# A change to a kernel

A Trainium2 kernel in Tile. Each change is traced through the code before it is run; then its result is given, and at the end why.

## The inputs

From the reference program:

~~~python
kernel_name = 'mk_sandwich_d1_jaxref_r4_25b501'
~~~

The reference program's inputs, by name, type and shape:

~~~text
L0_attn_hidden_states: float32 [16, 512, 256]
L0_attn_Wq: float32 [256, 256]
L0_attn_bq: float32 [256]
L0_attn_Wk: float32 [256, 256]
L0_attn_bk: float32 [256]
L0_attn_Wv: float32 [256, 256]
L0_attn_bv: float32 [256]
L0_ffn_ln_gamma: float32 [256]
L0_ffn_ln_beta: float32 [256]
L0_ffn_abel_w: float32 [256, 256]
L0_ffn_abel_b: float32 [256]
L0_ffn_moe_gate_w: float32 [256, 8]
L0_ffn_moe_gate_b: float32 [8]
L0_ffn_ew1: float32 [8, 256, 512]
L0_ffn_eb1: float32 [8, 512]
L0_ffn_ew2: float32 [8, 512, 256]
L0_ffn_eb2: float32 [8, 256]
L0_ffn_gens: float32 [3, 256, 256]
L0_ffn_gc_w: float32 [512, 1]
L0_ffn_gc_b: float32 [1]
~~~

## The kernel

This version passes the check below. Parts that the changes do not touch are left out, as marked.

~~~python
from contextlib import ExitStack
import concourse.bass as bass
import concourse.tile as tile
from concourse import bass_isa, mybir
from concourse._compat import with_exitstack
# ... lines 6 to 11 stand in the diff
PSUM = bass.MemoryType.PSUM
P = 128
B, S, D = 16, 512, 256
# ... lines 15 to 20 stand in the diff
HALVINGS = 2
MOST_HALVINGS = 100
BIG = 2.0**96
FAR = 2.0**80
ORDER = [1, 2, 0, 7, 3, 4, 5, 6]
MEET = [[(0, 320)], [(0, 512)], [(64, 448)], [(128, 256), (320, 512)]]
MET = [sum(hi - lo for lo, hi in runs) for runs in MEET]
RUNS = [(0, 0, 1, 2), (1, 0, 0, 1), (1, 64, 7, 1), (2, 0, 3, 2), (3, 0, 5, 2)]
@with_exitstack
# ... lines 30 to 53 stand in the diff
        ga = rp.tile([P, NROT, 2, D], F32, name="ga")
        nc.sync.dma_start(ga, a["gens"].rearrange("g (k p) c -> p g k c", p=P))
        gt = rp.tile([P, NROT, 2, D], F32, name="gt")
# ... lines 57 to 64 stand in the diff
            nc.vector.tensor_copy(eye[:, k, k * P : (k + 1) * P], ident)
        rows = rp.tile([P, NROT, 2], F32, name="rows")
        nc.vector.tensor_reduce(rows, ga, AX.X, ALU.add, apply_absolute_value=True)
        rowmax = rp.tile([P, NROT], F32, name="rowmax")
        nc.vector.tensor_reduce(rowmax, rows, AX.X, ALU.max)
        norm = rp.tile([P, NROT], F32, name="norm")
        nc.gpsimd.partition_all_reduce(norm, rowmax, P, bass_isa.ReduceOp.max)
        expo = rp.tile([P, NROT], I32, name="expo")
        nc.vector.tensor_scalar(
            expo, norm.bitcast(I32), 23, None, ALU.logical_shift_right
        )
        more = rp.tile([P, NROT], I32, name="more")
        nc.vector.tensor_scalar(more, expo, -126.0 - HALVINGS, 0.0, ALU.add, ALU.max)
        nc.vector.tensor_scalar(more, more, float(MOST_HALVINGS), None, ALU.min)
        nc.vector.tensor_scalar(expo, more, -1.0, 127.0 - HALVINGS, ALU.mult, ALU.add)
        scale = rp.tile([P, NROT], I32, name="scale")
        nc.vector.tensor_scalar(scale, expo, 23, None, ALU.logical_shift_left)
        scale = scale.bitcast(F32)
        xx = rp.tile([P, NROT, 2, D], F32, name="xx")
        xt = rp.tile([P, NROT, 2, D], F32, name="xt")
        def product(ps, lhs_t, rhs):
            for m in range(2):
                for k in range(2):
                    nc.tensor.matmul(
                        ps[:, m, :],
                        lhs_t[:, k, m * P : (m + 1) * P],
                        rhs[:, k, :],
                        start=k == 0,
                        stop=k == 1,
                    )
        for g in range(NROT):
            nc.vector.tensor_scalar(ga[:, g], ga[:, g], scale[:, g : g + 1], None, ALU.mult)
            nc.vector.tensor_scalar(gt[:, g], gt[:, g], scale[:, g : g + 1], None, ALU.mult)
            nc.vector.scalar_tensor_tensor(
                xx[:, g], ga[:, g], 1.0 / TAYLOR, eye, ALU.mult, ALU.add
            )
        for n in range(TAYLOR - 1, 0, -1):
            for g in range(NROT):
                ps = rps.tile([P, 2, D], F32, tag="a", name="horner")
                product(ps, gt[:, g], xx[:, g])
                nc.vector.scalar_tensor_tensor(
                    xx[:, g], ps, 1.0 / n, eye, ALU.mult, ALU.add
                )
        for g in range(NROT):
            ps = rps.tile([P, 2, D], F32, tag="b", name="flip")
            for k in range(2):
                for m in range(2):
                    nc.tensor.transpose(
                        ps[:, m, k * P : (k + 1) * P], xx[:, g, k, m * P : (m + 1) * P], ident
                    )
            nc.vector.tensor_copy(xt[:, g], ps)
        def square(g):
            ps = rps.tile([P, 2, D], F32, tag="a", name="sq")
            product(ps, xt[:, g], xx[:, g])
            ps_t = rps.tile([P, 2, D], F32, tag="b", name="sq_t")
            product(ps_t, xx[:, g], xt[:, g])
            nc.vector.tensor_copy(xx[:, g], ps)
            nc.scalar.copy(xt[:, g], ps_t)
        for _ in range(HALVINGS):
            for g in range(NROT):
                square(g)
        for g in range(NROT):
            times = nc.values_load(more[0:1, g : g + 1], min_val=0, max_val=MOST_HALVINGS)
            with tc.For_i(0, times, 1):
                square(g)
        ps = rps.tile([P, 2, D], F32, tag="a", name="r12")
        product(ps, xt[:, 1], xx[:, 2])
        nc.vector.tensor_copy(xx[:, 1], ps)
        ps = rps.tile([P, 2, D], F32, tag="a", name="r012")
        product(ps, xt[:, 0], xx[:, 1])
        nc.vector.tensor_copy(rot, ps)
# ... lines 136 to 142 stand in the diff
            st = pool.tile([P, 6], F32, tag="st", name="st")
            nc.vector.bn_stats(st, src(c))
            nc.vector.bn_aggr(mv[:, c, :], st)
        rs = pool.tile([P, 4], F32, tag="rs", name="rs")
        nc.vector.tensor_scalar(rs[:, :n], mv[:, :n, 1], EPS, None, ALU.add)
        nc.gpsimd.tensor_tensor(rs[:, :n], rs[:, :n], neghalf[:, :n], ALU.pow)
        return mv, rs
    def normed(dst, src, mv, rs, c):
        nc.vector.tensor_scalar(
            dst, src, mv[:, c, 0:1], rs[:, c : c + 1], ALU.subtract, ALU.mult
        )
    def flipped(pool, src, k):
        ps = pool.tile([P, 4, P], F32, tag="m", name="flip")
        for c in range(4):
            nc.tensor.transpose(ps[:, c, :], src[:, c, k * P : (k + 1) * P], ident)
        return ps.rearrange("p c t -> p (c t)")
    def met(c):
        at = 0
        for lo, hi in MEET[c]:
            yield slice(lo, hi), slice(at, at + hi - lo)
            at += hi - lo
    def attention(lowered):
        att = ctx.enter_context(ExitStack())
# ... lines 166 to 175 stand in the diff
            nc.scalar.dma_start(t, a[name].rearrange("(k p) c -> p k c", p=P))
            return t
        def const(name, shape, src):
            t = one.tile(shape, F32, name=name)
            nc.scalar.dma_start(t, src)
            return t
        wq, wk, wv = weight("wq", NG * P), weight("wk", NG * P), weight("wv", D)
        bq, bk = const("bq", [P, NG], a["bq"]), const("bk", [P, NG], a["bk"])
        bv = const("bv", [P, D], a["bv"].partition_broadcast(P))
        row_q, row_k = const("row_q", [P, S], a["row_q"]), const("row_k", [P, S], a["row_k"])
        vals = []
        for i in range(2):
            v = one.tile([P, 4, H, 32], F32, name=f"vals{i}")
            nc.gpsimd.memset(v, 0.0)
            nc.gpsimd.memset(v[:, :, :, HD : HD + 1], 1.0)
            vals.append(v)
        tops = []
        for i in range(3 if lowered else 0):
            t = one.tile([P, 4, P], F32, name=f"tops{i}")
            nc.gpsimd.memset(t, 0.0)
# ... lines 196 to 207 stand in the diff
            for i, (kept, w, bias, row) in enumerate(((qs, wq, bq, row_q), (ks, wk, bk, row_k))):
                for g in range(NG):
                    ps = ps_m.tile([P, S], F32, tag="m", name="proj")
                    for k in range(2):
                        nc.tensor.matmul(
                            ps,
                            w[:, k, g * P : (g + 1) * P],
                            ht[:, k, :],
                            start=k == 0,
                            stop=k == 1,
                        )
                    t = qk.tile([P, S], F32, tag="qk"[i], name="qk")
                    own = bias[:, g : g + 1]
                    if i == 1 and not lowered:
                        first = small.tile([P, 1], F32, name="first")
                        nc.vector.tensor_tensor(first, ps[:, 0:1], own, ALU.add)
                        nc.vector.tensor_tensor(first, own, first, ALU.subtract)
                        own = first
                    nc.vector.scalar_tensor_tensor(t, ps, own, row, ALU.add, ALU.add)
                    kept[b, g] = t
            for c in range(4):
                ps = ps_m.tile([P, D], F32, tag="m", name="projv")
                for k in range(2):
                    nc.tensor.matmul(
                        ps,
                        ht[:, k, c * P : (c + 1) * P],
                        wv[:, k, :],
                        start=k == 0,
                        stop=k == 1,
                    )
                nc.vector.tensor_tensor(
                    vals[b % 2][:, c, :, 0:HD],
                    ps.rearrange("p (h d) -> p h d", d=HD),
                    bv.rearrange("p (h d) -> p h d", d=HD),
                    ALU.add,
                )
        def largest(b, g):
            q, k = qs[b, g], ks[b, g]
            top = tops[(b * NG + g) % 3]
            for c in range(4):
                for two_heads in range(2):
                    ps = ps_s.tile([P, 2, S], F32, tag="s", name="score")
# ... lines 250 to 260 left out
                    nc.vector.tensor_reduce(
                        top[:, c, at : at + 33 : 32], ps[:, :, : MET[c]], AX.X, ALU.max
                    )
            nc.vector.tensor_tensor(q, q, flipped(ps_m, top, 0), ALU.add)
        def attend(b, g):
            q, k, v = qs[b, g], ks[b, g], vals[b % 2]
            po = ps_o.tile([P, S], F32, tag="o", name="att")
            order = (1, 2, 0, 3)
            def scores(c):
                got = []
                for two_heads in range(2):
                    ps = ps_s.tile([P, 2, S], F32, tag="s", name="score")
# ... lines 273 to 282 left out
                    pr = pp.tile([P, 2, S], F32, tag="p", name="prob")
                    nc.scalar.activation(
                        pr[:, :, : MET[c]], ps[:, :, : MET[c]], AF.Exp, scale=HD**-0.5
                    )
                    got.append(pr)
# ... lines 288 to 293 left out
                            v[:, c, 4 * g + t, :],
                            got[t // 2][:, t % 2, at],
                            start=c == order[0],
                            stop=c == order[-1] and at.stop == MET[c],
                        )
            before = None
            for c in order:
                got = scores(c)
                if before is not None:
                    weigh(*before)
                before = (c, got)
            weigh(*before)
            if g == 0:
                outs[b] = two.tile([P, NG, S], F32, tag="outs", name="outs")
            nc.scalar.copy(outs[b][:, g, :], po)
            del qs[b, g], ks[b, g]
        def close(b):
            o = outs.pop(b)
            ctxs = two.tile([P, 4, D], F32, name="ctxs")
            for c in range(4):
                ps = ps_m.tile([P, H, 32], F32, tag="m", name="back")
                for g in range(NG):
                    nc.tensor.transpose(
                        ps[:, 4 * g : 4 * g + 4, :].rearrange("p t d -> p (t d)"),
                        o[:, g, c * P : (c + 1) * P],
                        ident,
                    )
                rec = (
                    small.tile([P, H], F32, name="rec") if lowered else sums[:, 4 * b + c, :]
                )
                nc.vector.reciprocal(rec, ps[:, :, HD])
                nc.vector.tensor_tensor(
                    ctxs[:, c, :].rearrange("p (h d) -> p h d", d=HD),
                    ps[:, :, 0:HD],
                    rec.unsqueeze(2).to_broadcast([P, H, HD]),
                    ALU.mult,
                )
# ... lines 331 to 350 stand in the diff
            nc.vector.tensor_scalar(fine, flat, 1 / FAR, None, ALU.is_ge)
            nc.vector.scalar_tensor_tensor(fine, flat, FAR, fine, ALU.is_le, ALU.mult)
            least = one.tile([P, 1], F32, name="least")
            nc.vector.tensor_reduce(least, fine, AX.X, ALU.min)
            nc.vector.tensor_scalar(least, least, 0.5, None, ALU.is_lt)
            most = one.tile([P, 1], F32, name="most")
            nc.gpsimd.partition_all_reduce(most, least, P, bass_isa.ReduceOp.max)
            nc.vector.tensor_copy(left, most)
        att.close()
# ... lines 360 to 398 stand in the diff
                        nc.tensor.matmul(
                            ps[:, j, :],
                            w2t[:, k, m * P : (m + 1) * P],
                            rot[:, k, :],
# ... lines 403 to 565 stand in the diff
    t = f["L0_attn_hidden_states"].dtype
    def heads_apart(w):
        w = w.reshape(*w.shape[:-1], NG, 4, HD)
        wide = np.zeros((*w.shape[:-1], 32), t)
        wide[..., :HD] = w
        return wide.reshape(*w.shape[:-3], NG * P)
    block = np.repeat(ORDER, BLK)
    row_q, row_k = np.zeros((4, 32, S), t), np.zeros((4, 32, S), t)
    row_k[:, HD] = -1.0
    for n in range(8):
        meets = {0, 7, n} | ({n - 1, n + 1} & set(range(8)))
        met = np.isin(block, list(range(8) if n in (0, 7) else meets))
        row_q[:, HD + 1 + n] = block == n
        row_k[:, HD + 1 + n] = np.where(met, 0.0, -BIG)
    lower = np.broadcast_to(np.tril(np.ones((E, E), t), -1).reshape(-1), (P, 4, E * E))
    def cols(v):
        return v.reshape(-1, P).T
    got = {
        "x": f["L0_attn_hidden_states"],
        "wq": heads_apart(f["L0_attn_Wq"].T),
        "wk": heads_apart(f["L0_attn_Wk"].T),
        "wv": f["L0_attn_Wv"].T,
        "bq": cols(heads_apart(f["L0_attn_bq"])),
        "bk": cols(heads_apart(f["L0_attn_bk"])),
        "bv": f["L0_attn_bv"],
        "row_q": row_q.reshape(P, S),
        "row_k": row_k.reshape(P, S),
        "gamma": cols(f["L0_ffn_ln_gamma"]),
# ... lines 594 to 601 stand in the diff
        "gens_t": f["L0_ffn_gens"].transpose(0, 2, 1),
        "gcw": f["L0_ffn_gc_w"].reshape(-1),
        "gcb": f["L0_ffn_gc_b"],
        "lower": lower,
    }
    return {n: np.ascontiguousarray(v) for n, v in got.items()}
def kernel(**inputs):
    import concourse.bacc as bacc
    from concourse.bass_utils import run_bass_kernel_spmd
    nc = bacc.Bacc("TRN2", target_bir_lowering=False, num_devices=1)
    arrays, args = {}, {}
    for name, v in _laid_out(inputs).items():
        arrays[f"in_{name}"] = v
        args[name] = nc.dram_tensor(
            f"in_{name}", v.shape, mybir.dt.from_np(v.dtype), kind="ExternalInput"
        ).ap()
    out = nc.dram_tensor("out_x", (B, S, D), F32, kind="ExternalOutput").ap()
    with tile.TileContext(nc) as tc:
        kernel_body(tc, args, out)
    return run_bass_kernel_spmd(nc, [arrays], core_ids=[0]).results[0]["out_x"]
~~~

## The check

Each version is built for the chip and then run in the instruction-level simulator with its race detector on. The run must end, and the outputs must be finite and agree with the reference within bounds. A version can fail by a data race, a semaphore race, a deadlock, NaN or inf, wrong values, a read of memory that it has not written, or a refusal by the build. The simulator fills memory that was never written with NaN and refuses most reads of bytes that still belong to an earlier tile. Tile gives a tile its slot at its first write; tiles of one tag take their slots in the order in which the code first writes them, while other ready work may be reordered; a deadlock over slots is found when the kernel is built.

## Change 1, to the kernel above

~~~diff
--- before.py
+++ after.py
@@ -6,6 +6,7 @@
 from concourse.masks import make_identity
 F32 = mybir.dt.float32
 I32 = mybir.dt.int32
+BF16 = mybir.dt.bfloat16
 AF = mybir.ActivationFunctionType
 ALU = mybir.AluOpType
 AX = mybir.AxisListType
@@ -15,6 +16,10 @@
 H, HD, BLK = 16, 16, 64
 NG = H // 4
 E, HID = 8, 512
+G = 256
+PAGES = 2 * B * S // G + E - 1
+ROW = D + 4
+NOWHERE = 1 << 20
 NROT = 3
 EPS = 1e-5
 TAYLOR = 12
@@ -30,24 +35,25 @@
 def kernel_body(ctx: ExitStack, tc: tile.TileContext, a: dict, out: bass.AP):
     nc = tc.nc
     x = a["x"]
+    ENG = mybir.EngineType
     keep = ctx.enter_context(tc.tile_pool(name="keep", bufs=1))
     ident = keep.tile([P, P], F32, name="ident")
     make_identity(nc, ident)
     neghalf = keep.tile([P, 4], F32, name="neghalf")
     nc.gpsimd.memset(neghalf, -0.5)
-    def loaded(name, shape, src, engine=None):
-        t = keep.tile(shape, F32, name=name)
-        (engine or nc.scalar).dma_start(t, src)
-        return t
-    def place(b, store=False):
+    rot = keep.tile([P, 2, D], F32, name="rot")
+    left = keep.tile([P, 1], I32, name="left")
+    dram = ctx.enter_context(tc.tile_pool(name="dram", bufs=1, space=bass.MemoryType.DRAM))
+    slots_d = dram.tile([PAGES * G, ROW], F32, name="slots_d")
+    made_d = dram.tile([2 * B * S, D], F32, name="made_d")
+    x1_d = dram.tile([B, P, 4, D], F32, name="x1_d")
+    lin_d = dram.tile([B, P, 4, D], F32, name="lin_d")
+    eb2r_d = dram.tile([E, D], F32, name="eb2r_d")
+    def place(b, t, store=False):
         for c, p0, blk, n in RUNS:
-            here = xall[p0 : p0 + n * BLK, 4 * b + c, :]
+            here = t[p0 : p0 + n * BLK, c, :]
             there = (out if store else x)[b, blk * BLK : (blk + n) * BLK, :]
             nc.sync.dma_start(*((there, here) if store else (here, there)))
-    xall = keep.tile([P, 4 * B, D], F32, name="xall")
-    rot = keep.tile([P, 2, D], F32, name="rot")
-    eb2r = keep.tile([E, D], F32, name="eb2r")
-    left = keep.tile([P, 1], I32, name="left")
     with tc.tile_pool(name="rots", bufs=1) as rp, tc.tile_pool(
         name="rotps", bufs=2, space=PSUM
     ) as rps:
@@ -57,8 +63,6 @@
         nc.scalar.dma_start(gt, a["gens_t"].rearrange("g (k p) c -> p g k c", p=P))
         eb2t = rp.tile([P, 2, E], F32, name="eb2t")
         nc.scalar.dma_start(eb2t, a["eb2_t"].rearrange("(k p) e -> p k e", p=P))
-        for b in range(B):
-            place(b)
         eye = rp.tile([P, 2, D], F32, name="eye")
         nc.vector.memset(eye, 0.0)
         for k in range(2):
@@ -136,7 +140,9 @@
         ps = rps.tile([E, D], F32, tag="b", name="eb2ps")
         for k in range(2):
             nc.tensor.matmul(ps, eb2t[:, k, :], rot[:, k, :], start=k == 0, stop=k == 1)
+        eb2r = rp.tile([E, D], F32, name="eb2r")
         nc.vector.tensor_copy(eb2r, ps)
+        nc.sync.dma_start(eb2r_d, eb2r)
     def norms(pool, src, n):
         mv = pool.tile([P, 4, 2], F32, tag="mv", name="mv")
         for c in range(n):
@@ -166,10 +172,12 @@
         one = att.enter_context(tc.tile_pool(name="one", bufs=1))
         two = att.enter_context(tc.tile_pool(name="two", bufs=2))
         small = att.enter_context(tc.tile_pool(name="small", bufs=6))
+        xp = att.enter_context(tc.tile_pool(name="xp", bufs=4))
         qk = att.enter_context(tc.tile_pool(name="qk", bufs=6))
+        rt = att.enter_context(tc.tile_pool(name="route", bufs=2))
         pp = att.enter_context(tc.tile_pool(name="probs", bufs=6))
         ps_s = att.enter_context(tc.tile_pool(name="ps_s", bufs=2, space=PSUM))
-        ps_o = att.enter_context(tc.tile_pool(name="ps_o", bufs=1, space=PSUM))
+        ps_o = att.enter_context(tc.tile_pool(name="ps_o", bufs=2, space=PSUM))
         ps_m = att.enter_context(tc.tile_pool(name="ps_m", bufs=2, space=PSUM))
         def weight(name, cols):
             t = one.tile([P, 2, cols], F32, name=name)
@@ -196,12 +204,15 @@
             tops.append(t)
         if not lowered:
             sums = one.tile([P, B * 4, H], F32, name="sums")
-        qs, ks, outs = {}, {}, {}
+        qs, ks, outs, xs = {}, {}, {}, {}
+        def load(b):
+            xs[b] = xp.tile([P, 4, D], F32, name="x")
+            place(b, xs[b])
         def project(b):
-            mv, rs = norms(small, lambda c: xall[:, 4 * b + c, :], 4)
-            h = two.tile([P, 4, D], F32, name="h")
-            for c in range(4):
-                normed(h[:, c, :], xall[:, 4 * b + c, :], mv, rs, c)
+            mv, rs = norms(small, lambda c: xs[b][:, c, :], 4)
+            h = one.tile([P, 4, D], F32, name="h")
+            for c in range(4):
+                normed(h[:, c, :], xs[b][:, c, :], mv, rs, c)
             ht = two.tile([P, 2, S], F32, name="ht")
             for k in range(2):
                 nc.scalar.copy(ht[:, k, :], flipped(ps_m, h, k))
@@ -331,20 +342,219 @@
             mv, rs = norms(small, lambda c: ctxs[:, c, :], 4)
             for c in range(4):
                 normed(ctxs[:, c, :], ctxs[:, c, :], mv, rs, c)
-            here = xall[:, 4 * b : 4 * b + 4, :]
-            nc.gpsimd.tensor_tensor(here, here, ctxs, ALU.add)
+            nc.gpsimd.tensor_tensor(xs[b], xs[b], ctxs, ALU.add)
+            nc.sync.dma_start(x1_d[b], xs[b])
+        gamma, beta = const("gamma", [P, 2], a["gamma"]), const("beta", [P, 2], a["beta"])
+        wa = const("wa", [P, 2, D + E], a["wa"].rearrange("(k p) c -> p k c", p=P))
+        ba = const("ba", [P, D + E], a["ba"].partition_broadcast(P))
+        lower = const("lower", [P, 4, E * E], a["lower"])
+        under = lower[:, 0, :].rearrange("p (e f) -> p e f", e=E)
+        before = one.tile([P, 2, P], BF16, name="before")
+        nc.gpsimd.memset(before, 1.0)
+        nc.gpsimd.affine_select(
+            before[:, 0, :], before[:, 0, :], [[1, P]], ALU.is_gt, 0.0, channel_multiplier=-1
+        )
+        number = one.tile([P, 2, 4, E], F32, name="number")
+        nc.gpsimd.iota(
+            number,
+            [[0, 8], [1, E]],
+            channel_multiplier=0,
+            allow_small_or_imprecise_dtypes=True,
+        )
+        empty = one.tile([P, ROW], F32, name="empty")
+        nc.gpsimd.memset(empty, 0.0)
+        nc.gpsimd.memset(empty.bitcast(I32)[:, D : D + 1], NOWHERE)
+        nc.scalar.dma_start(
+            slots_d.rearrange("(n p) c -> p n c", p=P),
+            empty.unsqueeze(1).to_broadcast([P, PAGES * G // P, ROW]),
+        )
+        count = one.tile([P, 5, E], F32, name="count")
+        nc.vector.memset(count[:, 4, :], 0.0)
+        filled = one.tile([P, E], F32, name="filled")
+        nc.vector.memset(filled, 0.0)
+        behind = one.tile([P, E], F32, name="behind")
+        nc.vector.memset(behind, 0.0)
+        def route(b, lg, rows):
+            big = [P, 4, E, E]
+            over = rt.tile(big, F32, name="over")
+            ties = rt.tile(big, F32, name="ties")
+            others = lg.unsqueeze(2).to_broadcast(big)
+            own = lg.unsqueeze(3).to_broadcast(big)
+            nc.vector.tensor_tensor(over, others, own, ALU.is_gt)
+            nc.vector.tensor_tensor(ties, others, own, ALU.is_equal)
+            flat = "p c e f -> p (c e f)"
+            nc.gpsimd.tensor_tensor(
+                ties.rearrange(flat),
+                ties.rearrange(flat),
+                lower.rearrange("p c e -> p (c e)"),
+                ALU.mult,
+            )
+            nc.gpsimd.tensor_tensor(
+                over.rearrange(flat), over.rearrange(flat), ties.rearrange(flat), ALU.add
+            )
+            rank = rt.tile([P, 4, E], F32, name="rank")
+            nc.vector.tensor_reduce(rank, over, AX.X, ALU.add)
+            chosen = rt.tile([P, 2, 4, E], F32, name="chosen")
+            for r in range(2):
+                nc.vector.tensor_scalar(chosen[:, r], rank, float(r), None, ALU.is_equal)
+            either = rt.tile([P, 4, E], BF16, name="either")
+            nc.vector.tensor_scalar(either, rank, 2.0, None, ALU.is_lt)
+            first = rt.tile([P, 4], F32, name="top")
+            nc.vector.tensor_reduce(first, lg, AX.X, ALU.max)
+            work = rt.tile([P, 2, 4, E], F32, name="work")
+            nc.vector.tensor_tensor(work[:, 0], chosen[:, 1], lg, ALU.mult)
+            apart = rt.tile([P, 4], F32, name="apart")
+            nc.vector.tensor_reduce(apart, work[:, 0], AX.X, ALU.add)
+            nc.vector.tensor_tensor(apart, first, apart, ALU.subtract)
+            nc.scalar.activation(first, apart, AF.Tanh, scale=0.5)
+            nc.vector.tensor_scalar(rows[:, 0, :, D + 1], first, 0.5, 0.5, ALU.mult, ALU.add)
+            nc.vector.tensor_scalar(rows[:, 1, :, D + 1], first, -0.5, 0.5, ALU.mult, ALU.add)
+            ps = ps_m.tile([P, 2, 4, E], F32, tag="m", name="places")
+            for i in range(2):
+                nc.tensor.matmul(
+                    ps[:, i].rearrange("p c e -> p (c e)"),
+                    before[:, i, :],
+                    either.rearrange("p c e -> p (c e)"),
+                    start=True,
+                    stop=True,
+                )
+            nc.vector.tensor_copy(count[:, 0, :], count[:, 4, :])
+            for c in range(4):
+                nc.vector.tensor_tensor(
+                    count[:, c + 1, :], count[:, c, :], ps[:, 1, c, :], ALU.add
+                )
+            place_ = rt.tile([P, 4, E], F32, name="place_")
+            nc.vector.tensor_tensor(place_, ps[:, 0], count[:, 0:4, :], ALU.add)
+            whole = rt.tile([P, E], I32, name="whole")
+            nc.vector.tensor_scalar(whole, count[:, 4, :], float(G - 1), None, ALU.add)
+            nc.vector.tensor_scalar(
+                whole, whole, G.bit_length() - 1, None, ALU.logical_shift_right
+            )
+            now = rt.tile([P, E], F32, name="now")
+            nc.vector.tensor_copy(now, whole)
+            used = rt.tile([P, 1], F32, name="used")
+            nc.vector.tensor_reduce(used, filled, AX.X, ALU.add)
+            more = rt.tile([P, E], F32, name="more")
+            nc.vector.tensor_tensor(more, now, filled, ALU.subtract)
+            earlier = rt.tile([P, E, E], F32, name="earlier")
+            nc.vector.tensor_tensor(
+                earlier, under, more.unsqueeze(1).to_broadcast([P, E, E]), ALU.mult
+            )
+            ahead = rt.tile([P, E], F32, name="ahead")
+            nc.vector.tensor_reduce(ahead, earlier, AX.X, ALU.add)
+            nc.vector.scalar_tensor_tensor(
+                ahead, ahead, used, filled, ALU.add, ALU.subtract
+            )
+            step = rt.tile([P, E], F32, name="step")
+            nc.vector.scalar_tensor_tensor(
+                step, ahead, float(G), behind, ALU.mult, ALU.subtract
+            )
+            edge = rt.tile([P, E], F32, name="edge")
+            nc.vector.tensor_scalar(edge, filled, float(G), None, ALU.mult)
+            wide = [P, 4, E]
+            further = rt.tile(wide, F32, name="further")
+            nc.vector.tensor_tensor(
+                further, place_, edge.unsqueeze(1).to_broadcast(wide), ALU.is_ge
+            )
+            nc.vector.tensor_tensor(
+                further, further, step.unsqueeze(1).to_broadcast(wide), ALU.mult
+            )
+            nc.vector.tensor_tensor(
+                place_, place_, behind.unsqueeze(1).to_broadcast(wide), ALU.add
+            )
+            nc.vector.tensor_tensor(place_, place_, further, ALU.add)
+            nc.vector.tensor_scalar(more, more, 0.0, None, ALU.is_gt)
+            nc.vector.tensor_tensor(more, more, step, ALU.mult)
+            nc.vector.tensor_tensor(behind, behind, more, ALU.add)
+            nc.vector.tensor_copy(filled, now)
+            both = [P, 2, 4, E]
+            nc.vector.tensor_tensor(
+                work, chosen, place_.unsqueeze(1).to_broadcast(both), ALU.mult
+            )
+            slot = rt.tile([P, 2, 4], F32, name="slot")
+            nc.vector.tensor_reduce(slot, work, AX.X, ALU.add)
+            slot_i = rt.tile([P, 2, 4], I32, name="slot_i")
+            nc.vector.tensor_copy(slot_i, slot)
+            nc.gpsimd.tensor_tensor(
+                chosen.rearrange("p r c e -> p (r c e)"),
+                chosen.rearrange("p r c e -> p (r c e)"),
+                number.rearrange("p r c e -> p (r c e)"),
+                ALU.mult,
+            )
+            nc.vector.tensor_reduce(slot, chosen, AX.X, ALU.add)
+            nc.vector.tensor_copy(rows.bitcast(I32)[:, :, :, D + 2], slot)
+            nc.gpsimd.iota(
+                rows.bitcast(I32)[:, :, :, D],
+                [[B * S, 2], [P, 4]],
+                base=b * S,
+                channel_multiplier=1,
+            )
+            return slot_i
+        def enter(b):
+            x1 = xs.pop(b)
+            mv, rs = norms(small, lambda c: x1[:, c, :], 4)
+            xi = one.tile([P, 4, D], F32, name="xi")
+            for c in range(4):
+                normed(xi[:, c, :], x1[:, c, :], mv, rs, c)
+            mv, rs = norms(small, lambda c: xi[:, c, :], 4)
+            rows = two.tile([P, 2, 4, ROW], F32, name="rows")
+            z = rows[:, 0, :, 0:D]
+            for c in range(4):
+                normed(z[:, c, :], xi[:, c, :], mv, rs, c)
+            nc.gpsimd.tensor_copy(rows[:, 1, :, 0:D], z)
+            xn = one.tile([P, 2, S], F32, name="xn")
+            for k in range(2):
+                nc.vector.tensor_scalar(
+                    xn[:, k, :],
+                    flipped(ps_m, z, k),
+                    gamma[:, k : k + 1],
+                    beta[:, k : k + 1],
+                    ALU.mult,
+                    ALU.add,
+                )
+            lin = two.tile([P, 4, D + E], F32, name="lin")
+            for c in range(4):
+                ps = ps_m.tile([P, D + E], F32, tag="m", name="abel")
+                for k in range(2):
+                    nc.tensor.matmul(
+                        ps,
+                        xn[:, k, c * P : (c + 1) * P],
+                        wa[:, k, :],
+                        start=k == 0,
+                        stop=k == 1,
+                    )
+                nc.vector.tensor_tensor(lin[:, c, :], ps, ba, ALU.add)
+            nc.sync.dma_start(lin_d[b], lin[:, :, 0:D])
+            slot_i = route(b, lin[:, :, D : D + E], rows)
+            for c in range(4):
+                for r in range(2):
+                    nc.gpsimd.indirect_dma_start(
+                        slots_d,
+                        bass.IndirectOffsetOnAxis(slot_i[:, r, c : c + 1], 0),
+                        rows[:, r, c, :],
+                        None,
+                        bounds_check=PAGES * G - 1,
+                        oob_is_err=False,
+                    )
+        for b in range(2):
+            load(b)
         project(0)
         if lowered:
             largest(0, 0)
         for n in range(B * NG):
             b, g = divmod(n, NG)
+            if g == 0 and b + 2 < B:
+                load(b + 2)
             if g == 2 and b + 1 < B:
                 project(b + 1)
             if lowered and n + 1 < B * NG:
                 largest(*divmod(n + 1, NG))
             attend(b, g)
+            if g == 1 and b:
+                enter(b - 1)
             if g == NG - 1:
                 close(b)
+        enter(B - 1)
         if not lowered:
             flat = sums.rearrange("p c h -> p (c h)")
             fine = one.tile([P, B * 4 * H], F32, name="fine")
@@ -360,39 +570,34 @@
     attention(lowered=False)
     again = nc.values_load(left[0:1, 0:1], min_val=0, max_val=1)
     with tc.If(again > 0):
-        for b in range(B):
-            place(b)
         attention(lowered=True)
     with ExitStack() as ffn:
         one = ffn.enter_context(tc.tile_pool(name="wone", bufs=1))
         two = ffn.enter_context(tc.tile_pool(name="wtwo", bufs=2))
-        four = ffn.enter_context(tc.tile_pool(name="w4k", bufs=2))
-        small = ffn.enter_context(tc.tile_pool(name="wsmall", bufs=2))
-        ps_m = ffn.enter_context(tc.tile_pool(name="pw_m", bufs=2, space=PSUM))
-        ps_h = ffn.enter_context(tc.tile_pool(name="pw_h", bufs=3, space=PSUM))
-        ps_e = ffn.enter_context(tc.tile_pool(name="pw_e", bufs=3, space=PSUM))
-        def const(name, shape, src):
-            t = one.tile(shape, F32, name="w_" + name)
+        ps_t = ffn.enter_context(tc.tile_pool(name="pw_t", bufs=2, space=PSUM))
+        ps_h = ffn.enter_context(tc.tile_pool(name="pw_h", bufs=4, space=PSUM))
+        ps_e = ffn.enter_context(tc.tile_pool(name="pw_e", bufs=2, space=PSUM))
+        def const(name, shape, src, dtype=F32):
+            t = one.tile(shape, dtype, name="w_" + name)
             nc.scalar.dma_start(t, src)
             return t
         gamma, beta = const("gamma", [P, 2], a["gamma"]), const("beta", [P, 2], a["beta"])
-        wa = const("wa", [P, 2, D + E], a["wa"].rearrange("(k p) c -> p k c", p=P))
-        ba = const("ba", [P, D + E], a["ba"].partition_broadcast(P))
-        eb1 = const("eb1", [P, E, HID // P], a["eb1"])
         gcw = const("gcw", [P, 2 * D], a["gcw"].partition_broadcast(P))
         gcb = const("gcb", [P, 1], a["gcb"].partition_broadcast(P))
-        lower = const("lower", [P, 4, E * E], a["lower"])
         nc.vector.tensor_scalar(gcb, gcb, 0.5, None, ALU.mult)
-        w1, w2 = [], []
+        whose = const(
+            "whose",
+            [1, PAGES],
+            slots_d.bitcast(I32).rearrange("(n g) c -> n g c", g=G)[:, 0, D + 2].unsqueeze(0),
+            I32,
+        )
+        eb2r = const("eb2r", [P, E, D], eb2r_d.partition_broadcast(P))
+        w2 = one.tile([P, E, HID // P, D], F32, name="w2")
         for e in range(E):
-            w = one.tile([P, 2, HID], F32, name=f"w1_{e}")
-            nc.sync.dma_start(w, a["ew1"][e].rearrange("(k p) c -> p k c", p=P))
-            w1.append(w)
-            w2t = four.tile([P, 2, HID], F32, tag="4k", name="w2t")
+            w2t = two.tile([P, 2, HID], F32, name="w2t")
             nc.scalar.dma_start(w2t, a["ew2_t"][e].rearrange("(k p) c -> p k c", p=P))
-            w = one.tile([P, HID // P, D], F32, name=f"w2_{e}")
             for half in range(2):
-                ps = ps_m.tile([P, 2, D], F32, tag="m", name="w2r")
+                ps = ps_h.tile([P, 2, D], F32, tag="h", name="w2r")
                 for j in range(2):
                     m = 2 * half + j
                     for k in range(2):
@@ -403,163 +608,150 @@
                             start=k == 0,
                             stop=k == 1,
                         )
-                nc.vector.tensor_copy(w[:, 2 * half : 2 * half + 2, :], ps)
-            w2.append(w)
-        def route(lg):
-            big = [P, 4, E, E]
-            over = small.tile(big, F32, name="over")
-            ties = small.tile(big, F32, name="ties")
-            others = lg.unsqueeze(2).to_broadcast(big)
-            own = lg.unsqueeze(3).to_broadcast(big)
-            nc.vector.tensor_tensor(over, others, own, ALU.is_gt)
-            nc.vector.tensor_tensor(ties, others, own, ALU.is_equal)
-            flat = "p c e f -> p (c e f)"
-            nc.gpsimd.tensor_tensor(
-                ties.rearrange(flat),
-                ties.rearrange(flat),
-                lower.rearrange("p c e -> p (c e)"),
-                ALU.mult,
-            )
-            nc.gpsimd.tensor_tensor(
-                over.rearrange(flat), over.rearrange(flat), ties.rearrange(flat), ALU.add
-            )
-            rank = small.tile([P, 4, E], F32, name="rank")
-            nc.vector.tensor_reduce(rank, over, AX.X, ALU.add)
-            first = small.tile([P, 4], F32, name="first")
-            nc.vector.tensor_reduce(first, lg, AX.X, ALU.max)
-            w = small.tile([P, 4, E], F32, name="w")
-            nc.vector.scalar_tensor_tensor(w, rank, 1.0, lg, ALU.is_equal, ALU.mult)
-            apart = small.tile([P, 4], F32, name="apart")
-            nc.vector.tensor_reduce(apart, w, AX.X, ALU.add)
-            nc.vector.tensor_tensor(apart, first, apart, ALU.subtract)
-            share = small.tile([P, 4, 2], F32, name="share")
-            nc.scalar.activation(first, apart, AF.Tanh, scale=0.5)
-            nc.vector.tensor_scalar(share[:, :, 0], first, 0.5, 0.5, ALU.mult, ALU.add)
-            nc.vector.tensor_scalar(share[:, :, 1], first, -0.5, 0.5, ALU.mult, ALU.add)
-            w_2 = small.tile([P, 4, E], F32, name="w_2")
-            nc.vector.scalar_tensor_tensor(
-                w, rank, 0.0, share[:, :, 0:1].to_broadcast([P, 4, E]), ALU.is_equal, ALU.mult
-            )
-            nc.vector.scalar_tensor_tensor(
-                w_2, rank, 1.0, share[:, :, 1:2].to_broadcast([P, 4, E]), ALU.is_equal, ALU.mult
-            )
-            nc.vector.tensor_tensor(w, w, w_2, ALU.add)
-            return w
-        def enter(b):
-            mv, rs = norms(small, lambda c: xall[:, 4 * b + c, :], 4)
-            xi = two.tile([P, 4, D], F32, name="xi")
-            for c in range(4):
-                normed(xi[:, c, :], xall[:, 4 * b + c, :], mv, rs, c)
-            mv, rs = norms(small, lambda c: xi[:, c, :], 4)
-            z = four.tile([P, 4, D], F32, tag="4k", name="z")
-            for c in range(4):
-                normed(z[:, c, :], xi[:, c, :], mv, rs, c)
-            xn = two.tile([P, 2, S], F32, name="xn")
+                nc.vector.tensor_copy(w2[:, e, 2 * half : 2 * half + 2, :], ps)
+        def fetch(n):
+            e = nc.values_load(
+                whose[0:1, n : n + 1],
+                engines=[ENG.SP, ENG.PE, ENG.DVE],
+                min_val=0,
+                max_val=E - 1,
+                skip_runtime_bounds_check_because="each is below E, or 0",
+            )
+            w1 = two.tile([P, 2 * HID + HID // P], F32, name="w1")
+            nc.sync.dma_start(w1, a["w1"][bass.ds(e, 1)].rearrange("e p c -> p (e c)"))
+            rows = two.tile([P, 2, ROW], F32, name="rows", bufs=4)
+            nc.sync.dma_start(
+                rows, slots_d[n * G : (n + 1) * G, :].rearrange("(j p) c -> p j c", p=P)
+            )
+            ps = ps_t.tile([P, 2, 2, P], F32, name="flip")
+            xn = two.tile([P, 2, G], F32, name="xn")
             for k in range(2):
+                for j in range(2):
+                    nc.tensor.transpose(
+                        ps[:, k, j, :], rows[:, j, k * P : (k + 1) * P], ident
+                    )
                 nc.vector.tensor_scalar(
                     xn[:, k, :],
-                    flipped(ps_m, z, k),
+                    ps[:, k].rearrange("p j t -> p (j t)"),
                     gamma[:, k : k + 1],
                     beta[:, k : k + 1],
                     ALU.mult,
                     ALU.add,
                 )
-            lin = one.tile([P, 4, D + E], F32, name="lin")
-            for c in range(4):
-                ps = ps_m.tile([P, D + E], F32, tag="m", name="abel")
+            return e, w1, rows, xn
+        def hidden(w1, xn):
+            h = two.tile([P, HID // P, G], F32, name="hid")
+            for m in range(HID // P):
+                ps = ps_h.tile([P, G], F32, tag="h", name="hid_ps")
                 for k in range(2):
                     nc.tensor.matmul(
                         ps,
-                        xn[:, k, c * P : (c + 1) * P],
-                        wa[:, k, :],
+                        w1[:, k * HID + m * P : k * HID + (m + 1) * P],
+                        xn[:, k, :],
                         start=k == 0,
                         stop=k == 1,
                     )
-                nc.vector.tensor_tensor(lin[:, c, :], ps, ba, ALU.add)
-            both = two.tile([P, 4, 2 * D], F32, name="both")
-            nc.scalar.activation(both[:, :, 0:D], lin[:, :, 0:D], AF.Gelu)
-            w = route(lin[:, :, D : D + E])
-            wt_ps = ps_m.tile([E, 4, P], F32, tag="m", name="wt_ps")
-            for c in range(4):
-                nc.tensor.transpose(wt_ps[:, c, :], w[:, c, :], ident)
-            wt = one.tile([E, 4, P], F32, name="wt")
-            nc.scalar.copy(wt, wt_ps)
-            for half in range(2):
-                ps = ps_m.tile([P, 2, D], F32, tag="m", name="bias")
-                for j in range(2):
+                nc.scalar.activation(
+                    h[:, m, :], ps, AF.Gelu, bias=w1[:, 2 * HID + m : 2 * HID + m + 1]
+                )
+            return h
+        def result(e, rows, h):
+            made = two.tile([P, 2, D], F32, name="made")
+            ps = ps_e.tile([P, 2, D], F32, name="eo")
+            for j in range(2):
+                for m in range(HID // P):
                     nc.tensor.matmul(
-                        ps[:, j, :], wt[:, 2 * half + j, :], eb2r, start=True, stop=True
-                    )
-                nc.scalar.copy(both[:, 2 * half : 2 * half + 2, D : 2 * D], ps)
-            return xi, xn, both, w
-        def experts(xn, both, w):
-            def hidden(e):
-                h = two.tile([P, HID // P, S], F32, name="hid")
-                for m in range(HID // P):
-                    ps = ps_h.tile([P, S], F32, tag="h", name="hid_ps")
-                    for k in range(2):
-                        nc.tensor.matmul(
-                            ps,
-                            w1[e][:, k, m * P : (m + 1) * P],
-                            xn[:, k, :],
-                            start=k == 0,
-                            stop=k == 1,
-                        )
-                    nc.scalar.activation(h[:, m, :], ps, AF.Gelu, bias=eb1[:, e, m : m + 1])
-                return h
-            def result(e, h):
-                for half in range(2):
-                    ps = ps_e.tile([P, 2, D], F32, tag="e", name="eo")
-                    for j in range(2):
-                        c = 2 * half + j
-                        for m in range(HID // P):
-                            nc.tensor.matmul(
-                                ps[:, j, :],
-                                h[:, m, c * P : (c + 1) * P],
-                                w2[e][:, m, :],
-                                start=m == 0,
-                                stop=m == HID // P - 1,
-                            )
-                    for j in range(2):
-                        c = 2 * half + j
-                        acc = both[:, c, D : 2 * D]
-                        nc.vector.scalar_tensor_tensor(
-                            acc, ps[:, j, :], w[:, c, e : e + 1], acc, ALU.mult, ALU.add
-                        )
-            h = hidden(0)
-            for e in range(E):
-                later = hidden(e + 1) if e + 1 < E else None
-                result(e, h)
-                h = later
-        def leave(b, xi, both):
-            gate = small.tile([P, 4], F32, name="gate")
-            for c in range(4):
-                junk = one.tile([P, 2 * D], F32, name="junk")
-                nc.vector.tensor_tensor_reduce(
-                    junk, both[:, c, :], gcw, 1.0, 0.0, ALU.mult, ALU.add, gate[:, c : c + 1]
-                )
-            nc.scalar.activation(gate, gate, AF.Tanh, bias=gcb, scale=0.5)
-            nc.vector.tensor_scalar(gate, gate, 0.5, 0.5, ALU.mult, ALU.add)
-            abel, moe = both[:, :, 0:D], both[:, :, D : 2 * D]
-            nc.gpsimd.tensor_tensor(moe, moe, abel, ALU.subtract)
+                        ps[:, j, :],
+                        h[:, m, j * P : (j + 1) * P],
+                        w2[:, bass.ds(e, 1), m, :].rearrange("p e d -> p (e d)"),
+                        start=m == 0,
+                        stop=m == HID // P - 1,
+                    )
+            for j in range(2):
+                nc.vector.tensor_tensor(
+                    made[:, j, :],
+                    ps[:, j, :],
+                    eb2r[:, bass.ds(e, 1), :].rearrange("p e d -> p (e d)"),
+                    ALU.add,
+                )
+                nc.vector.tensor_scalar(
+                    made[:, j, :], made[:, j, :], rows[:, j, D + 1 : D + 2], None, ALU.mult
+                )
+                nc.gpsimd.indirect_dma_start(
+                    made_d,
+                    bass.IndirectOffsetOnAxis(rows.bitcast(I32)[:, j, D : D + 1], 0),
+                    made[:, j, :],
+                    None,
+                    bounds_check=2 * B * S - 1,
+                    oob_is_err=False,
+                )
+        fetched = fetch(0)
+        h = hidden(*fetched[1::2])
+        for n in range(PAGES):
+            e, _, rows, _ = fetched
+            if n + 1 < PAGES:
+                fetched = fetch(n + 1)
+                later = hidden(*fetched[1::2])
+            result(e, rows, h)
+            h = later
+    with ExitStack() as end:
+        one = end.enter_context(tc.tile_pool(name="eone", bufs=1))
+        four = end.enter_context(tc.tile_pool(name="efour", bufs=4))
+        small = end.enter_context(tc.tile_pool(name="esmall", bufs=4))
+        gcw = one.tile([P, 2 * D], F32, name="e_gcw")
+        nc.scalar.dma_start(gcw, a["gcw"].partition_broadcast(P))
+        gcb = one.tile([P, 1], F32, name="e_gcb")
+        nc.scalar.dma_start(gcb, a["gcb"].partition_broadcast(P))
+        nc.vector.tensor_scalar(gcb, gcb, 0.5, None, ALU.mult)
+        def leave(b):
+            x1 = four.tile([P, 4, D], F32, name="x1")
+            nc.sync.dma_start(x1, x1_d[b])
+            abel = four.tile([P, 4, D], F32, name="abel")
+            nc.sync.dma_start(abel, lin_d[b])
+            moe = four.tile([P, 2, 4, D], F32, name="moe")
+            for r in range(2):
+                nc.scalar.dma_start(
+                    moe[:, r],
+                    made_d.rearrange("(r b c p) d -> r b p c d", r=2, b=B, p=P)[r, b],
+                )
+            nc.scalar.activation(abel, abel, AF.Gelu)
+            mv, rs = norms(small, lambda c: x1[:, c, :], 4)
+            xi = four.tile([P, 4, D], F32, name="xi")
+            for c in range(4):
+                normed(xi[:, c, :], x1[:, c, :], mv, rs, c)
             nc.gpsimd.tensor_tensor(xi, xi, abel, ALU.add)
+            y = moe[:, 0]
+            nc.vector.tensor_tensor(y, y, moe[:, 1], ALU.add)
+            gate = small.tile([P, 4, 2], F32, name="gate")
+            for c in range(4):
+                for i, t in enumerate((abel, y)):
+                    junk = four.tile([P, D], F32, name="junk")
+                    nc.vector.tensor_tensor_reduce(
+                        junk,
+                        t[:, c, :],
+                        gcw[:, i * D : (i + 1) * D],
+                        1.0,
+                        0.0,
+                        ALU.mult,
+                        ALU.add,
+                        gate[:, c, i : i + 1],
+                    )
+            g = small.tile([P, 4], F32, name="g")
+            nc.vector.tensor_tensor(g, gate[:, :, 0], gate[:, :, 1], ALU.add)
+            nc.scalar.activation(g, g, AF.Tanh, bias=gcb, scale=0.5)
+            nc.vector.tensor_scalar(g, g, 0.5, 0.5, ALU.mult, ALU.add)
+            nc.gpsimd.tensor_tensor(y, y, abel, ALU.subtract)
             for c in range(4):
                 nc.vector.scalar_tensor_tensor(
-                    xi[:, c, :], moe[:, c, :], gate[:, c : c + 1], xi[:, c, :], ALU.mult, ALU.add
+                    xi[:, c, :], y[:, c, :], g[:, c : c + 1], xi[:, c, :], ALU.mult, ALU.add
                 )
             mv, rs = norms(small, lambda c: xi[:, c, :], 4)
             for c in range(4):
                 normed(xi[:, c, :], xi[:, c, :], mv, rs, c)
-            here = xall[:, 4 * b : 4 * b + 4, :]
-            nc.gpsimd.tensor_tensor(here, here, xi, ALU.add)
-            place(b, store=True)
-        entered = enter(0)
+            nc.gpsimd.tensor_tensor(x1, x1, xi, ALU.add)
+            place(b, x1, store=True)
         for b in range(B):
-            xi, xn, both, w = entered
-            if b + 1 < B:
-                entered = enter(b + 1)
-            experts(xn, both, w)
-            leave(b, xi, both)
+            leave(b)
 def _laid_out(i):
     import numpy as np
     f = {n: np.asarray(v) for n, v in i.items()}
@@ -594,8 +786,13 @@
         "beta": cols(f["L0_ffn_ln_beta"]),
         "wa": np.concatenate([f["L0_ffn_abel_w"], f["L0_ffn_moe_gate_w"]], 1),
         "ba": np.concatenate([f["L0_ffn_abel_b"], f["L0_ffn_moe_gate_b"]]),
-        "ew1": f["L0_ffn_ew1"],
-        "eb1": f["L0_ffn_eb1"].reshape(E, HID // P, P).transpose(2, 0, 1),
+        "w1": np.concatenate(
+            [
+                f["L0_ffn_ew1"].reshape(E, 2, P, HID).transpose(0, 2, 1, 3).reshape(E, P, 2 * HID),
+                f["L0_ffn_eb1"].reshape(E, HID // P, P).transpose(0, 2, 1),
+            ],
+            2,
+        ),
         "ew2_t": f["L0_ffn_ew2"].transpose(0, 2, 1),
         "eb2_t": f["L0_ffn_eb2"].T,
         "gens": f["L0_ffn_gens"],
~~~

### Trace

1. Hunks in order.
- Constants: `BF16`, `G = 256`, `PAGES = 2*16*512//256 + 7 = 71`, `ROW = 260`, `NOWHERE = 1<<20`.
- Head: `xall` removed; DRAM tiles `slots_d` [18176, 260], `made_d` [16384, 256], `x1_d`, `lin_d`, `eb2r_d`; `place` takes a tile.
- Early `place` loop removed; `eb2r` moves to `rots` and is stored to `eb2r_d`.
- Attention pools: `xp` (4), `route` (2), `ps_o` 1 to 2 bufs.
- `load(b)`; `h` moves to `one`.
- `close` stores `x1_d[b]`; `enter`, `route` move into attention, with new constants, a fill of `slots_d`, and indirect scatters of `rows`.
- FFN: PSUM pools 2/4/2, `whose`, one `w2`, a loop over 71 pages scattering into `made_d`.
- New `end` phase; host packs `w1`.

2. PSUM. Attention: `ps_s` [P,2,512] fp32 is 2 banks × 2 = 4; `ps_o` 2; `ps_m` tag "m" 2, with `abel` at 264×4 = 1056 bytes and `places` at 256 bytes. Total 8 of 8. FFN: `flip` 2048 bytes × 2, tag "h" 2048 bytes × 4, `eo` × 2: 8 again. Both fit exactly.

3. Attention SBUF per partition, plain pass. `one`: wq, wk 4096 each, wv 2048, bv 1024, row_q/row_k 4096, vals 2×8192, sums 4096, fine 4096, h, xi, xn 4096 each, wa 2112, ba 1056, lower 1024, before 512, number 256, empty 1040: about 59 KiB. `two` per buf: ht 4096, outs 8192, ctxs 4096, rows 8320, lin 4224 = 28928, so 56.5 KiB. `xp` 16, `qk` 2 tags × 6 × 2 = 24, `probs` 24, `route` about 7, `keep` about 2.6, `small` under 1. Sum near 190 KiB. The lowered pass swaps sums and fine (8 KiB) for tops (6 KiB). The Trainium skill, SBUF — State Buffer, gives about 208 KiB usable, leaving some 18 KiB.

4. Slots of `xp`. Loads 0, 1, then `load(b+2)` at g == 0. `xs[b]` is last read in `enter(b)` at (b+1, g=1), plus the `x1_d` store. At (2, 0), `load(4)` needs the slot of `xs[0]`, released at (1, 1); live are 1, 2, 3, 4. Four bufs suffice, and at b = 13 `load(15)` is the last.

5. Who writes every byte of `rows` [P,2,4,260] before the scatter? Columns 0:256 come from `normed(z...)` and `tensor_copy(rows[:, 1, :, 0:D], z)`. Column 256: `iota(rows.bitcast(I32)[:, :, :, D], ...)`. Column 257: the two `tensor_scalar(rows[:, r, :, D + 1], ...)`. Column 258: `tensor_copy(rows.bitcast(I32)[:, :, :, D + 2], slot)`. Column 259 = D+3 has no writer in `enter` or `route`. The scatter's source is `rows[:, r, c, :]`, all 260 columns. So `enter(0)` at n = 5 (b=1, g=1) reads 4 unwritten bytes in each partition, first at c=0, r=0.

6. What do those bytes hold? `two` opens after `rots` has closed. `rots` holds ga, gt, xx, xt at 6 KiB each, eye 2 KiB, eb2r 1 KiB and small tiles, roughly 28 KiB. Whether the first `rows` slot overlaps that space depends on the allocator, which is not printed. `rows` has 2 bufs and 16 tiles, so that question is not needed: `enter(2)` takes a slot used by an earlier `rows` tile. Its column 259 is never written under the new tile, so those bytes still belong to a predecessor or to nobody. Either way the scatter reads memory that the tile has not written, which the check lists as a failure.

7. Does the column reach an output if the copy is let through? In the FFN, `rows` is read at 0:256 (transposes), D+1 and D; `whose` reads D+2. Column 259 enters no arithmetic. A NaN there would only travel through `slots_d` and back into SBUF; outputs stay finite. The fault is the read itself, not the values.

8. Places. `before[:,0]` keeps 1 where column − partition > 0, so `ps[:,0]` counts earlier partitions; `before[:,1]` gives totals. Both matmuls have start and stop set and write disjoint columns, each overwriting, with both operands BF16 holding 0/1. `count[:,0]` is copied from `count[:,4]` (memset 0), then four adds. Trip b=0 with counts 130 each: whole = 385>>8 = 1, used = 0, more = 1, ahead = e, step = 256e, edge = 0, slot = place + 256e. Trip 1 with 260: now = 2, used = 8, ahead = 8+e−1, step = 256·7; place 256 maps to 256+256e+1792 = 256(8+e), page 8+e. Right. An expert may open two pages in a batch (up to 512 tokens); they are consecutive, so one step serves. When the count equals the edge and more = 0, no chosen place reaches the edge. Pages used: the sum of ceil(count/256) with total 16384 is at most 64+7 = 71.

9. `whole` takes an fp32 sum of integers below 2^24 into I32, then a shift by 8 in I32 to I32; exact. `NOWHERE` = 2^20 is exact, and exceeds `bounds_check=16383` with `oob_is_err=False`, so empty slots are dropped. Unused pages carry expert 0 from the zero memset, within `max_val`.

10. Index and result. iota gives r·8192 + b·512 + c·128 + p, matching "(r b c p) d" in `leave`. Each token has ranks 0 and 1 exactly once thanks to the tie term, so all 16384 rows of `made_d` are written once, indices unique. `(ps + eb2r[e]) × share` summed over r equals the former bias-plus-experts sum.

11. DRAM ordering. The fill, scatters and reloads go through pool tiles, so Tile orders them by access; each scatter names the whole `slots_d`. The fill's source is a step-0 broadcast, which the Trainium skill, DMA: Bandwidth & Descriptors, permits for a source; 142 descriptors per partition × 8 partitions per engine is far below 65,535. The lowered pass refills `slots_d`, resets `count`, `filled`, `behind`, and reloads x itself.

12. Build risks. `whose` reads 71 single elements at a stride of 66560 elements, a non-contiguous last dimension; the skill says this lowers to one descriptor per element, and whether the builder objects is not shown. `e` is loaded on SP, PE and DVE, the three engines that use `bass.ds(e, 1)`; the dynamic operand of the matmul is the moving one. 71 value loads consume registers, two live at a time in program order. FFN SBUF: w2 32 KiB, eb2r 8, rest small. `end`: (4+4+8+4+1)×4 = 84 KiB. None of these yields a refusal from the printed lines.

13. FFN slots. `fetch(n+1)` precedes `result(n)`: `w1`, `xn`, `hid` have two live of 2, `rows` two of 4. No cycle forms. `hidden(*fetched[1::2])` picks `w1` and `xn`.

14. Weighing. Space, slots, routing arithmetic and ordering close. Possible builder refusals (step 12) would come earliest but are not supported by a printed line. The fault present on every schedule is the read of column D+3 of `rows` by `indirect_dma_start(..., rows[:, r, c, :], ...)`, met at `enter(0)` or at the latest when a slot is reused. A pass requires the simulator to tolerate unwritten bytes in an indirect DMA source. The forecast is a failure by a read of unwritten or stale memory.

Verdict before the run: it reads memory that it has not written, or goes out of bounds (chance of passing: 20 in 100).

### Result

The version read memory that it had not written, or went out of bounds.

~~~text
RuntimeError: Attempt to read data for sbuf tensor rows_1329 (id: 159) accessed memory that's partially uninitialized
~~~

## Trying a fix

Step 5 found it: `rows_1329` is, by its base name and missing bytes, a `rows` tile of `enter`. "Partially uninitialized" fits its column D + 3, which `rows[:, r, c, :]` hands to the scatter. A repair can write that column for both ranks and all four chunks.

~~~diff
--- before.py
+++ after.py
@@ -503,4 +503,5 @@
                 normed(z[:, c, :], xi[:, c, :], mv, rs, c)
             nc.gpsimd.tensor_copy(rows[:, 1, :, 0:D], z)
+            nc.gpsimd.memset(rows[:, :, :, D + 3 : ROW], 0.0)
             xn = one.tile([P, 2, S], F32, name="xn")
             for k in range(2):
~~~

The memset fills the last column in each of the 16 `rows` tiles, so columns 0 to 259 all have a writer before the scatters, in both attention passes. It takes no space and touches no column that is used. The main risk is a second fault behind the first: the scatters into `made_d`, the strided load of `whose` and the dynamic expert slices may not have been simulated yet. Chance of passing: 80 in 100.

The patched version passed the check.

The pass confirms that column `D + 3` was the missing part and that the later parts named as risks, among them the `made_d` scatters and the load of `whose`, satisfy the check; the patched version was not run on a chip. The message names no bytes, and the page loop has a tile named `rows` too, but its load fills that tile whole, and the patch touches only the tile of `enter`. The memset removes the read that the check refuses; since no reader uses the column, it changes no output, so the patch only quiets the check. It adds one GpSimd instruction per `enter`. The row's width is another place to mend.

## Why change 1 failed

The deciding rule comes from the check and the message: a DMA's read of unwritten SBUF bytes fails, even when no arithmetic uses them. Before the change, `z` was a tile of `D` columns per chunk, and `normed` filled it. The code shows that only the checker objects: on a chip the stale word would be copied into `slots_d` and back, and no later reader uses it.

The trace in hindsight. Step 5 decided it by listing the writers of `rows`. Step 3 is high in "about 59 KiB": its own items for `one` add to 58224 bytes, 56.9 KiB, which moves the total to about 188 KiB, still under 208. In step 8, "counts 130 each" is more than a batch can give: 8 × 130 = 1040 choices against 2 × 512 = 1024; the mapping that it illustrates holds. Step 13 counts too many live tiles for `w1` and `xn`: `hidden(n)` reads them last, before `fetch(n + 1)` writes the next ones, so in program order one of each is live; of `w1`, `xn` and `hid`, only `hid` has two. Its conclusion, that no cycle forms, holds. Step 6 noted that slot placement is not printed and did not rest on it. Step 12 left builder behaviour open; the run reached the simulator, so the strided `whose` load and the 71 value loads built. The doubt of step 14 is settled: the simulator refuses unwritten bytes in such a source.

To carry over. When a change packs data and extra fields into a padded row and a DMA moves the whole row, list the writer of every column up to the row width; a padding column with no writer is a read of unwritten memory.
